# A change to a kernel

A Trainium2 kernel in raw Bass. Each change is traced through the code before it is run; then its result is given, and at the end why.

## The inputs

From the reference program:

~~~python
kernel_name = 'mk_seq_preln_d2_jaxref_r4_8d7461'
~~~

The reference program's inputs, by name, type and shape:

~~~text
L0_attn_X: float32 [8, 512, 256]
L0_attn_w_G: float32 [8, 4, 256]
L0_attn_b_G: float32 [8, 4]
L0_attn_w_K: float32 [8, 64, 256]
L0_attn_w_V: float32 [8, 64, 256]
L0_attn_w_Q: float32 [8, 64, 256]
L0_attn_w_O: float32 [512, 256]
L0_attn_init_K_rec: float32 [4, 32, 64]
L0_attn_init_V_rec: float32 [4, 32, 64]
L0_ffn_ln1_weight: float32 [256]
L0_ffn_ln1_bias: float32 [256]
L0_ffn_ln2_weight: float32 [256]
L0_ffn_ln2_bias: float32 [256]
L0_ffn_qkv_weight: float32 [384, 256]
L0_ffn_proj_weight: float32 [256, 256]
L0_ffn_router_weight: float32 [256, 8]
L0_ffn_moe_w1: float32 [8, 256, 512]
L0_ffn_moe_w2: float32 [8, 512, 256]
L1_attn_WQ: float32 [16, 16, 256]
L1_attn_WK: float32 [16, 16, 256]
L1_attn_WV: float32 [16, 16, 256]
L1_attn_WO: float32 [256, 256]
L1_attn_gamma: float32 [256]
L1_attn_beta: float32 [256]
L1_ffn_w_gate: int32 [768, 256]
L1_ffn_w_up: int32 [768, 256]
L1_ffn_w_down: int32 [256, 768]
~~~

## The kernel

This version passes the check below. Parts that the changes do not touch are left out, as marked.

~~~python
from contextlib import ExitStack
import numpy as np
import concourse.bass as bass
from concourse import mybir
F32 = mybir.dt.float32
BF16 = mybir.dt.bfloat16
I32 = mybir.dt.int32
U32 = mybir.dt.uint32
ALU = mybir.AluOpType
ACT = mybir.ActivationFunctionType
AX = mybir.AxisListType
P = 128
NB, T, D = 8, 512, 256
NT = NB * T // P
TS = T // P
KC = D // P
EPS = 1e-5
H0, E0, L0, DK = 8, 4, 32, 64
WIN = L0 + T
# ... lines 20 to 22 left out
NE, FE = 8, 512
CAP = 1280
SLOTS = NE * CAP
# ... lines 26 to 29 left out
def bc(ap, shape):
    return ap.broadcast_to(shape)
class Chain:
    def __init__(self, eng, sem, base=0):
        self.eng, self.sem, self.base, self.n = eng, sem, base, 0
    def step(self, ins):
        self.n += 1
        ins.then_inc(self.sem, 1)
        self.eng.wait_ge(self.sem, self.base + self.n)
    def mark(self, ins):
        self.n += 1
        ins.then_inc(self.sem, 1)
        return self.n
    def after(self, n):
        self.eng.wait_ge(self.sem, self.base + n)
def pass_gate(k, eng):
    eng.sem_inc(k.gates_passed, 1)
class Kernel:
    def __init__(self, nc, a, out):
        self.nc, self.a, self.out = nc, a, out
        self.n = 0
        self.finished, self.stage_sems, self.stage = [], [], None
    def sb(self, ctx, name, shape, dt=F32):
        return ctx.enter_context(self.nc.sbuf_tensor(name, shape, dt))
    def ps(self, ctx, name, shape, dt=F32):
        return ctx.enter_context(self.nc.psum_tensor(name, shape, dt))
    def sem(self, ctx, name):
        s = ctx.enter_context(self.nc.semaphore(name))
        if ctx is self.stage:
            self.stage_sems.append(s)
        return s
# ... lines 61 to 65 left out
def build(nc, a, out):
    k = Kernel(nc, a, out)
    with ExitStack() as ctx:
        k.X = k.sb(ctx, "X", [P, NT, D])
# ... lines 70 to 72 left out
        k.ident = k.sb(ctx, "ident", [P, P])
        k.ones = k.sb(ctx, "ones", [P, P])
        k.mhalf = k.sb(ctx, "mhalf", [P, NT])
        k.stored = k.sem(ctx, "out_stored")
# ... lines 77 to 79 left out
        k.xT_dram = nc.dram_tensor("x_turned", (P, KC, NB * T), F32, kind="Internal").ap()
        k.y_dram = nc.dram_tensor("expert_out", (SLOTS + P, D), F32, kind="Internal").ap()
        with ExitStack() as c1:
            k.Rec = k.sb(c1, "Rec", [P, NB, WIN, E0])
# ... lines 84 to 91 left out
        with ExitStack() as c2:
# ... lines 93 to 96 left out
            k.LG = k.sb(c2, "LG", [P, NB, TS, NE])
# ... lines 98 to 102 left out
            route(k, w)
            experts(k)
            retention(k, w)
        swiglu(k)
class RecurrenceWeights:
    def __init__(self, k, ctx):
        self.wg = k.sb(ctx, "wg", [P, KC, H0 * E0])
# ... lines 110 to 115 stand in the diff
        a = self.a
        sp.dma_start(self.wg[:, :, :], a["wg"].rearrange("(k p) n -> p k n", p=P)).then_inc(self.loaded, 16)
# ... lines 118 to 123 stand in the diff
        self.wo = k.sb(ctx, "wo", [P, 4, D])
        self.window_mask = k.sb(ctx, "window_mask", [P, E0 * 2 * L0])
        NQ = T // L0
        self.QT = [k.sb(ctx, f"QT{r}", [P, 2, NQ, 4, L0]) for r in range(2)]
        self.XS = k.sb(ctx, "XS", [P, KC, T])
        self.loaded, self.sel_loaded = k.sem(ctx, "w_weights"), k.sem(ctx, "w_sel_loaded")
        self.x_ready = k.sem(ctx, "w_x_ready")
        self.a = k.a
        self.k = k
    def load(self, sp):
        a = self.a
        sp.dma_start(self.wq[:, :, :], a["wq"].rearrange("(k p) n -> p k n", p=P)).then_inc(self.loaded, 16)
        sp.dma_start(self.wo[:, :, :], a["wo"].rearrange("(k p) n -> p k n", p=P)).then_inc(self.loaded, 16)
        sp.dma_start(self.window_mask[DK:P, :], a["mask"]).then_inc(self.loaded, 16)
        for r in range(2):
            sp.dma_start(self.QT[r][DK:P, :, :, :, :].rearrange("p g b h t -> p (g b h t)"), a["sel"]).then_inc(self.sel_loaded, 16)
    def load_turned(self, sp):
        sp.dma_start(self.XS[:, :, :], self.k.xT_dram[:, :, 0:T]).then_inc(self.x_ready, 16)
def setup(k, following):
    nc, a = k.nc, k.a
    with ExitStack() as ctx:
# ... lines 145 to 151 left out
        def _(sp):
            for n in range(NB):
                sp.dma_start(k.X[:, n * TS:(n + 1) * TS, :],
                             a["x"][n * T:(n + 1) * T, :].rearrange("(i p) c -> p i c", p=P)
                             ).then_inc(parts[n // (NB // 2)], 16)
            sp.dma_start(k.ident[:, :], a["ident"]).then_inc(const, 16)
# ... lines 158 to 160 left out
        def _(pool):
            nc.gpsimd.memset(k.mhalf[:, :], -0.5).then_inc(ones_set, 1)
            nc.gpsimd.memset(k.ones[:, :], 1.0).then_inc(ones_set, 1)
        @block.vector
        def _(dve):
            for n in range(2):
                dve.wait_ge(parts[n], 64)
                for t in range(n * NT // 2, (n + 1) * NT // 2):
                    nc.vector.bn_stats(k.BST[:, t, :], k.X[:, t, :]).then_inc(stats, 1)
def stats_steps(nc, chain, bst, mean, var, tmp, ready):
    me, mo, ve, vo = bst[:, :, 1], bst[:, :, 4], bst[:, :, 2], bst[:, :, 5]
    m1 = chain.mark(nc.vector.tensor_tensor(mean, me, mo, ALU.add))
    m2 = chain.mark(nc.vector.tensor_tensor(tmp, me, mo, ALU.subtract))
# ... lines 174 to 180 left out
    nc.vector.tensor_scalar(var, var, 1.0 / D, EPS, ALU.mult, ALU.add).then_inc(ready, 1)
class RowStats:
    def __init__(self, k, ctx):
        self.k, self.n = k, k.n
        self.tmp = k.sb(ctx, f"ln{k.n}_tmp", [P, NT])
        self.var = k.sb(ctx, f"ln{k.n}_var", [P, NT])
        k.n += 1
    def sums(self, dve):
        k = self.k
        chain = Chain(dve, k.ln_steps, self.n * 6)
        stats_steps(k.nc, chain, k.BST[:, :, :], k.mean[:, :], self.var[:, :], self.tmp[:, :], k.ln_var)
        assert chain.n == 6
# ... lines 193 to 196 left out
            k.nc.gpsimd.tensor_tensor(k.rstd[:, r], self.var[:, r], k.mhalf[:, r], ALU.pow).then_inc(k.ln_root, 1)
    def ready(self, eng, part):
        eng.wait_ge(self.k.ln_root, self.n * 2 + part + 1)
def normalise(k, dst, tile):
    return k.nc.vector.tensor_scalar(dst, k.X[:, bass.ds(tile, 1), :], k.mean[:, bass.ds(tile, 1)],
                                     k.rstd[:, bass.ds(tile, 1)], ALU.subtract, ALU.mult)
# ... lines 203 to 236 stand in the diff
        init_set = k.sem(ctx, "r_init_set")
        zero = k.sb(ctx, "zero_rows", [P, D])
# ... lines 239 to 460 stand in the diff
    QB = 32
    NQ = T // QB
    KW = 2 * L0
    SP2 = 2 * NQ
    NV = (NQ + 1 + 3) // 4
    made_at = {1: ("Q", 0), 2: ("Q", 1), 4: ("V", 0), 5: ("Q", 2), 6: ("Q", 3), 7: ("V", 1), 8: ("V", 2),
# ... lines 467 to 469 left out
    assert MADE == 8 + NV
    LAST_V = order.index(("V", NV - 1))
    scale = 1.0 / 8.0
    with ExitStack() as ctx:
        k.open_stage(ctx)
        wq, wo, window_mask, weights = w.wq, w.wo, w.window_mask, w.loaded
# ... lines 476 to 478 left out
        V = [k.sb(ctx, f"V{r}", [P, NQ + 1, DK]) for r in range(2)]
        mx = k.sb(ctx, "mx", [P, 2, 2])
        nm = k.sb(ctx, "nm", [P, 2, 2])
        sums = k.sb(ctx, "sums", [P, 4, 2])
# ... lines 483 to 510 left out
        class At:
            def __init__(self, j, s, lag):
                w = s - lag
                self.g = j * SP2 + w
                self.r, self.q = (w % SP2) // NQ, w % NQ
                self.t = j * 2 + w // NQ
                self.following = not (isinstance(self.t, int) and self.t == NB - 1)
# ... lines 518 to 527 left out
        def _(pool):
# ... lines 529 to 532 left out
            def cover(t):
                rows = k.Rec[DK:P, bass.ds(t, 1), :, :].rearrange("p a t e -> p (a t e)")
# ... lines 535 to 551 left out
        def _(pe):
# ... lines 553 to 557 left out
            def make(t, n, bank=psB, banks=1):
                what, part = order[n]
                pe.wait_ge(b_evac, t * MADE + n + 1 - min(n, banks - 1))
                if what == "Q":
                    pe.wait_ge(x_ready, t * 16 + 16)
                    pair, half = part // 2, part % 2
# ... lines 564 to 652 left out
            def turned(b):
                act.wait_ge(o_ready, b.g + 1 + 2)
                act.wait_ge(z_ready, b.t * TS + b.q // 4 + 1)
                nc.scalar.copy(YT[:, :, b.q * QB:(b.q + 1) * QB],
                               psO[b.q % 2][:, 0:P].rearrange("p (h t) -> p h t", h=4)).then_inc(y_evac, 1)
            def step(j, s, late):
                if late >= 0:
                    b = At(j, s, 0)
                    exponentials(b)
                if b3 := lagging(j, s, late, 3):
                    turned(b3)
                if late >= 0 and b.q in made_at and b.following:
                    made(b.t + 1, 1 - b.r, order.index(made_at[b.q]))
# ... lines 666 to 678 left out
            def normed(b):
                dve.wait_ge(e_done, b.g * 2 + 2 + 4)
                nc.vector.reciprocal(rs[:, b.q % 2, :], sums[:, b.q % 4, :]).then_inc(rs_done, 1)
                dve.wait_ge(rs_done, b.g + 1)
                for hg in range(2):
                    ins = nc.vector.tensor_scalar(probs[:, b.q % 4, hg, :], probs[:, b.q % 4, hg, :],
                                                  rs[:, b.q % 2, hg:hg + 1], None, ALU.mult)
                ins.then_inc(n_done, 1)
            def turned(b):
                dve.wait_ge(p_ready, b.g + 1 + 4)
                dve.wait_ge(o_ready, b.g + 1)
                nc.vector.tensor_copy(PT[:, b.q % 2, :, :, :], psP[b.q % 2][:, :, :, :]).then_inc(p_evac, 1)
# ... lines 691 to 698 left out
            def step(j, s, late):
                if late >= 0:
                    maxima(At(j, s, 0))
                if b1 := lagging(j, s, late, 1):
                    normed(b1)
                if b2 := lagging(j, s, late, 2):
                    turned(b2)
                b6 = lagging(j, s, late, 6)
                if b6 and b6.q % 4 == 3:
                    add(b6)
# ... lines 709 to 718 left out
        XN = k.sb(ctx, "p_XN", [P, TS, D])
        XT = k.sb(ctx, "p_XT", [P, KC, T])
        psT = [k.ps(ctx, f"p_psT{c}", [P, T]) for c in range(KC)]
        psQ = [k.ps(ctx, f"p_psQ{s}", [P, QKVW]) for s in range(4)]
        weights = k.sem(ctx, "p_weights")
        steps, var_ready, root = k.sem(ctx, "p_steps"), k.sem(ctx, "p_var_ready"), k.sem(ctx, "p_root")
        xn_ready, t_ready, t_evac = k.sem(ctx, "p_xn_ready"), k.sem(ctx, "p_t_ready"), k.sem(ctx, "p_t_evac")
        q_ready, q_evac = k.sem(ctx, "p_q_ready"), k.sem(ctx, "p_q_evac")
        rows = RowStats(k, ctx)
# ... lines 728 to 798 left out
    S = NB
    G = 4
# ... lines 801 to 820 left out
        AT = k.sb(ctx, "o_AT", [P, 2, KC, P])
        mean, var = k.sb(ctx, "o_mean", [P, S]), k.sb(ctx, "o_var", [P, S])
        tmp, rstd = k.sb(ctx, "o_tmp", [P, S]), k.sb(ctx, "o_rstd", [P, S])
        XN = k.sb(ctx, "o_XN", [P, 4, D])
        XT = k.sb(ctx, "o_XT", [P, 2, KC, P])
        psA = [k.ps(ctx, f"o_psA{s}", [P, KC, P]) for s in range(2)]
        psH = [k.ps(ctx, f"o_psH{s}", [P, D]) for s in range(2)]
        psT = [k.ps(ctx, f"o_psT{s}", [P, KC, P]) for s in range(2)]
        psL = k.ps(ctx, "o_psL", [P, S, NE])
        weights, steps = k.sem(ctx, "a_weights"), k.sem(ctx, "a_steps")
# ... lines 831 to 837 left out
        xn_ready, t_ready, t_evac = k.sem(ctx, "a_xn_ready"), k.sem(ctx, "a_t_ready"), k.sem(ctx, "a_t_evac")
# ... lines 839 to 922 left out
            def turned(j, s):
                pe.wait_ge(xn_ready, j * S + s + 1)
                pe.wait_ge(t_evac, (j * S + s) * KC + KC)
                for c in range(KC):
                    mm = pe.transpose(psT[s % 2][:, c, :], XN[:, s % 4, c * P:(c + 1) * P], k.ident[:, :])
                mm.then_inc(t_ready, 1)
# ... lines 929 to 1024 left out
            def normed(j, s):
                dve.wait_ge(t_ready, j * S + s + 1)
                dve.wait_ge(row_stored[s % 4], j * 32 + (s // 4 * 16 + 16))
                hs = k.HS[:, bass.ds(j + s * TS, 1), :].rearrange("p a c -> p (a c)")
                nc.vector.tensor_scalar(XN[:, s % 4, :], hs, mean[:, s:s + 1], rstd[:, s:s + 1],
                                        ALU.subtract, ALU.mult).then_inc(xn_ready, 1)
# ... lines 1031 to 1074 left out
def route(k, following):
    nc, a = k.nc, k.a
    NA = SLOTS // P
    G = 8
    NG = NT * 2 // G
    with ExitStack() as ctx:
        k.open_stage(ctx)
        before = k.sb(ctx, "before", [P, P])
# ... lines 1083 to 1088 left out
        both = k.sb(ctx, "both", [P, NT, NE])
# ... lines 1090 to 1096 left out
        place = k.sb(ctx, "place", [P, 2, NT, 2])
        row_of = k.sb(ctx, "row_of", [P, 2, G, P])
        tile_of = k.sb(ctx, "tile_of", [P, 2, G, NA])
        psR = k.ps(ctx, "o_psR", [P, NT, NE])
        psI = k.ps(ctx, "o_psI", [P, NA])
        weights, steps = k.sem(ctx, "o_weights"), k.sem(ctx, "o_steps")
# ... lines 1103 to 1203 left out
def experts(k):
    nc, a = k.nc, k.a
    CH = 2 * P
# ... lines 1207 to 1213 left out
        XT = k.sb(ctx, "e_XT", [P, 2, KC, CH])
# ... lines 1215 to 1339 left out
    def __init__(self, k, ctx):
        self.wqkv = k.sb(ctx, "n_wqkv", [P, KC, 3 * D])
        self.wo = k.sb(ctx, "n_wo", [P, KC, D])
        self.gam, self.bet = k.sb(ctx, "n_gam", [P, KC]), k.sb(ctx, "n_bet", [P, KC])
        self.rotC, self.rotS = k.sb(ctx, "rotC", [P, TS, 2 * D]), k.sb(ctx, "rotS", [P, TS, 2 * D])
        self.causal = k.sb(ctx, "causal", [P, P])
        self.carry = k.sb(ctx, "carry", [P, KC, P])
        self.group = k.sb(ctx, "group", [P, KC, H1])
        self.parity = k.sb(ctx, "parity", [P, 2])
        self.loaded = k.sem(ctx, "n_weights")
        self.a = k.a
# ... lines 1351 to 1365 left out
def retention(k, w):
    nc, a = k.nc, k.a
    with ExitStack() as ctx:
# ... lines 1369 to 1371 left out
        weights = w.loaded
        cidx = k.sb(ctx, "cidx", [P, 2, 2], U32)
        YG = k.sb(ctx, "YG", [P, 2, 2, D])
# ... lines 1375 to 1377 left out
        XN = k.sb(ctx, "n_XN", [P, 2, D])
        XT = k.sb(ctx, "n_XT", [P, 2, KC, P])
# ... lines 1380 to 1382 left out
        V = k.sb(ctx, "n_V", [P, 2, D])
        Vpar = [k.sb(ctx, f"Vpar{par}", [P, 2, D]) for par in range(2)]
        KT = k.sb(ctx, "n_KT", [P, 2, KC, P])
        QT = k.sb(ctx, "n_QT", [P, 2, KC, P])
# ... lines 1387 to 1395 left out
        spread = k.sb(ctx, "n_spread", [P, H1, DH])
        RN = k.sb(ctx, "n_RN", [P, KC, P])
        RT = k.sb(ctx, "n_RT", [P, KC, P])
# ... lines 1399 to 1404 left out
        psR, psNew = psRS[:, 0, :, :], psRS[:, 1, :, :]
        psInv, psVar = psR, psQK[:, 0:H1]
        zeroed = k.sem(ctx, "n_zeroed")
        xn_ready, xt_ready, xt_evac = k.sem(ctx, "n_xn_ready"), k.sem(ctx, "n_xt_ready"), k.sem(ctx, "n_xt_evac")
# ... lines 1409 to 1430 left out
        def stream(eng, step):
            def peeled(g):
                step(g // TS, g % TS, lambda d: 0 <= g + d < NT)
            for g in range(-3, TS):
                peeled(g)
            with eng.Fori(1, NB - 1) as i:
                for s in range(TS):
                    step(i, s, lambda d: True)
            for g in range(NT - TS, NT + 3):
                peeled(g)
        class Chunk:
            def __init__(self, i, s, lag):
                w = s + lag
                self.g, self.i, self.s, self.x = i * TS + w, i + w // TS, w % TS, w % 2
                self.pair = i * (TS // 2) + w // 2
                self.states = self.i * (TS - 1) + self.s
                self.adds = self.i * (TS - 2) + max(self.s - 1, 0)
                self.ends = self.s == TS - 1
# ... lines 1449 to 1451 left out
        def _(pe):
# ... lines 1453 to 1492 left out
            def from_state(c):
                pe.wait_ge(st_done, c.g + 2)
                for h in range(KC):
                    pe.matmul(psR[:, h, :], state[:, h, :], QT[:, c.x, h, :], start=(h == 0), stop=False,
                              skip_group_check=True)
            def from_chunk(c):
                pe.wait_ge(s_masked, c.g * 4 + 4 + 4)
                pe.wait_ge(vpar_ready, c.g + 1)
                for h in range(KC):
                    for par in range(2):
                        for r in range(4):
                            n = (h * 4 + r) * 2
                            mm = pe.matmul(psR[32 * r:32 * r + 32, h, :], Vpar[par][:, c.x, n * DH:(n + 2) * DH],
                                           ST[:, r, h, par, :], start=False, stop=(r == 3 and h == 1 and par == 1),
                                           skip_group_check=True)
# ... lines 1508 to 1533 left out
            def step(i, s, has):
                new, one, two, three = Chunk(i, s, 0), Chunk(i, s, -1), Chunk(i, s, -2), Chunk(i, s, -3)
# ... lines 1536 to 1557 left out
        def _(act):
# ... lines 1559 to 1563 left out
            act.wait_ge(weights, 16 * 10)
            act.wait_ge(zeroed, 3)
            def deviation(c):
                act.wait_ge(stat_ready, c.g + 1)
                act.wait_ge(xn_ready, c.g + 1)
                nc.scalar.activation(std[:, c.x, :], stat[:, c.x, 1:2], ACT.Sqrt, bias=eps[:, 0:1]).then_inc(std_ready, 1)
            def x_turned(c):
                act.wait_ge(xt_ready, c.g + 1)
                nc.scalar.copy(XT[:, c.x, :, :], psX[:, :, :]).then_inc(xt_evac, 1)
            def values(c):
                act.wait_ge(v_ready, c.g + 1)
                nc.scalar.copy(V[:, c.x, :], psV[:, :]).then_inc(v_evac, 1)
            def values_parted(c):
                act.wait_ge(v_evac, c.g + 2)
                for par in range(2):
                    def side(x):
                        return x.rearrange("p (g h d) -> p g h d", h=2, d=DH)[:, :, par, :]
                    ins = nc.scalar.copy(side(Vpar[par][:, c.x, :]), side(V[:, c.x, :]))
                ins.then_inc(vpar_ready, 1)
            def result_read(c):
                act.wait_ge(r_ready, c.g + 1)
                act.wait_ge(rn_ready, c.g + 1)
                nc.scalar.copy(R[:, c.x, :, :], psR[:, :, :]).then_inc(r_read, 1)
# ... lines 1587 to 1589 left out
            def inverse_spread(c):
                act.wait_ge(inverse_done, c.g + 1)
                nc.scalar.copy(spread[:, :, :], bc(inv[:, :].unsqueeze(2), [P, H1, DH])).then_inc(inv_spread, 1)
            def scaled(c):
                act.wait_ge(rn_ready, c.g + 1 + 2)
                for h in range(KC):
                    ins = nc.scalar.activation(RT[:, h, :], RN[:, h, :], ACT.Identity, bias=bet[:, h:h + 1],
                                               scale=gam[:, h:h + 1])
                ins.then_inc(rt_ready, 1)
            def keys_turned(c):
                act.wait_ge(x_ready, c.g + 2)
                for par in range(2):
                    ins = nc.scalar.activation(KT[:, par, :, :], psK[:, 0, :, :], ACT.Copy, scale=parity[:, par:par + 1])
                ins.then_inc(x_evac, 1)
            def queries_turned(c):
                nc.scalar.copy(QT[:, c.x, :, :], psK[:, 1, :, :]).then_inc(x_evac, 1)
            def step(i, s, has):
                new, one, two, three = Chunk(i, s, 0), Chunk(i, s, -1), Chunk(i, s, -2), Chunk(i, s, -3)
                if has(-3):
                    scaled(three)
# ... lines 1610 to 1617 stand in the diff
                if has(1):
                    x_turned(Chunk(i, s, 1))
                if has(-2):
                    inverse_spread(two)
# ... lines 1622 to 1627 stand in the diff
            k.clear_finished()
            pool.sem_inc(rot_ready, 1)
            pool.sem_inc(rows_used, 2)
            for par in range(2):
                nc.gpsimd.memset(Vpar[par][:, :, :], 0.0).then_inc(zeroed, 1)
            nc.gpsimd.memset(eps[:, :], EPS).then_inc(zeroed, 1)
            pool.wait_ge(zeroed, 3)
            def row(t, g):
                return t[:, bass.ds(g, 1), :].rearrange("p a c -> p (a c)")
            def gathered(c):
# ... lines 1638 to 1641 left out
                for j in range(2):
                    pool.indirect_dma_start(YG[:, c.x, j, :], None, k.y_dram[:, :],
                                            bass.IndirectOffsetOnAxis(ap=cidx[:, c.x, j:j + 1], axis=0)).then_inc(got[c.x], 16)
            def squared(c):
                pool.wait_ge(r_read, c.g + 2)
                pool.wait_ge(m_ready, c.g) if not isinstance(c.g, int) or c.g else None
                x = R[:, c.x, :, :]
                nc.gpsimd.tensor_tensor(sq[:, :, :], x, x, ALU.mult).then_inc(sq_ready, 1)
# ... lines 1650 to 1654 left out
            def step(i, s, has):
                if has(3):
                    gathered(Chunk(i, s, 3))
                if has(0):
                    rotated(Chunk(i, s, 0))
                if has(-2):
                    squared(Chunk(i, s, -2))
            stream(pool, step)
        @block.vector
        def _(dve):
# ... lines 1665 to 1669 left out
            dve.sem_inc(xn_ready, 2)
            dve.sem_inc(z_added, 3)
            dve.wait_ge(weights, 16 * 10)
# ... lines 1673 to 1685 left out
            def arrived(c, j):
# ... lines 1687 to 1690 left out
                ins = nc.vector.scalar_tensor_tensor(row(k.X, c.g), YG[:, c.x, j, :], row(k.prob, c.g)[:, j:j + 1], row(k.X, c.g),
# ... lines 1692 to 1707 left out
            def rotate(c):
# ... lines 1709 to 1711 left out
                for x in range(2):
                    def lane(y, z):
                        return y.rearrange("p (n two) -> p n two", two=2)[:, :, z]
                    ins = nc.vector.tensor_tensor(lane(m2[:, :], x), lane(psQK[:, :], 1 - x), lane(rotS[:, c.s, :], x), ALU.mult)
# ... lines 1716 to 1748 left out
            def step(i, s, has):
                new, one, two, three = Chunk(i, s, 0), Chunk(i, s, -1), Chunk(i, s, -2), Chunk(i, s, -3)
# ... lines 1751 to 1775 left out
def swiglu(k):
    nc, a = k.nc, k.a
    M = FF // P
    with ExitStack() as ctx:
# ... lines 1780 to 1782 left out
        XN = k.sb(ctx, "f_XN", [P, TS, D])
        XT = k.sb(ctx, "f_XT", [P, KC, T])
        SG = k.sb(ctx, "f_SG", [P, 2, T])
        HT = k.sb(ctx, "f_HT", [P, M, T])
        psT = [k.ps(ctx, f"f_psT{c}", [P, T]) for c in range(KC)]
        psG = [k.ps(ctx, f"f_psG{s}", [P, T]) for s in range(2)]
# ... lines 1789 to 1791 left out
        xn_ready, t_ready, t_evac = k.sem(ctx, "f_xn_ready"), k.sem(ctx, "f_t_ready"), k.sem(ctx, "f_t_evac")
        g_ready, g_done, u_done = k.sem(ctx, "f_g_ready"), k.sem(ctx, "f_g_done"), k.sem(ctx, "f_u_done")
        y_ready, y_added = k.sem(ctx, "f_y_ready"), k.sem(ctx, "f_y_added")
        rows = RowStats(k, ctx)
# ... lines 1796 to 1836 left out
        def _(act):
            act.sem_inc(t_evac, 2)
            act.sem_inc(g_done, 2)
            def turned(i):
                act.wait_ge(t_ready, i + 2)
                for c in range(KC):
                    nc.scalar.copy(XT[:, c, :], psT[c][:, :]).then_inc(t_evac, 1)
            def gates(i):
                for m in range(M):
                    act.wait_ge(g_ready, (i * M + m) * 2 + 1)
                    act.wait_ge(u_done, i * M + m + 1)
                    nc.scalar.activation(SG[:, m % 2, :], psG[m % 2][:, :], ACT.Silu, scale=QSCALE).then_inc(g_done, 1)
# ... lines 1849 to 1861 left out
        def _(dve):
# ... lines 1863 to 1867 left out
            def normed(i):
                dve.wait_ge(t_ready, i + 1)
                for u in range(TS):
                    normalise(k, XN[:, u, :], i * TS + u).then_inc(xn_ready, 1)
            def hidden(i):
                for m in range(M):
                    dve.wait_ge(g_ready, (i * M + m) * 2 + 2)
                    dve.wait_ge(g_done, i * M + m + 1 + 2)
                    dve.wait_ge(y_ready, i * TS + TS)
                    nc.vector.scalar_tensor_tensor(HT[:, m, :], psU[m % 2][:, :], QSCALE, SG[:, m % 2, :],
                                                   ALU.mult, ALU.mult).then_inc(u_done, 1)
            def add(i):
                for u in range(TS):
                    dve.wait_ge(y_ready, i * TS + u + 1 + 4)
                    x = k.X[:, bass.ds(i * TS + u, 1), :].rearrange("p a c -> p (a c)")
                    nc.vector.scalar_tensor_tensor(x, psY[u % 2][:, :], QSCALE, x, ALU.mult, ALU.add).then_inc(y_added, 1)
# ... lines 1884 to 1897 left out
def lay_out(x):
# ... lines 1899 to 1908 left out
    q, s = np.arange(32)[:, None], np.arange(64)[None, :]
    at = np.concatenate([np.broadcast_to(s, (32, 64)), np.broadcast_to((s - L0) % 64, (32, 64))])
    q = np.concatenate([q, q])
    seen = (at > q) & (at <= q + L0)
    c["mask"] = f(np.repeat(np.where(seen, 0.0, NEG).astype(np.float32), E0, axis=1))
    sel = np.zeros((2, 32, 2, T // 64, 2, 4, 32), np.float32)
    for odd in range(2):
        sel[odd, :, :, :, odd, :, :] = np.eye(32, dtype=np.float32)[:, None, None, None, :]
    c["sel"] = f(sel.reshape(64, -1))
    col = lambda v: f(v.reshape(KC, P).T)
    c["qkv1"] = f(x["L0_ffn_qkv_weight"].T)
    c["proj"] = f(x["L0_ffn_proj_weight"].T)
    c["router"] = f(x["L0_ffn_router_weight"])
    c["ln1w"], c["ln1b"] = col(x["L0_ffn_ln1_weight"]), col(x["L0_ffn_ln1_bias"])
# ... lines 1923 to 1928 stand in the diff
    c["wqkv1"] = f(np.concatenate([flat(x["L1_attn_WQ"]), flat(x["L1_attn_WK"]), flat(x["L1_attn_WV"])]).T)
    c["wo1"] = f(x["L1_attn_WO"])
    c["gamma"], c["beta"] = col(x["L1_attn_gamma"]), col(x["L1_attn_beta"])
    c["rotC"], c["rotS"], c["carry"] = decay_tables()
    heads = np.arange(KC)[None, :, None] * (P // DH) + np.arange(P)[:, None, None] // DH
    c["group"] = np.where(heads == np.arange(H1)[None, None, :], 1.0 / DH, 0.0).astype(np.float32)
    c["parity"] = (np.arange(P)[:, None] // DH % 2 == np.arange(2)[None, :]).astype(np.float32)
    c["causal"] = np.triu(np.ones((P, P), np.float32))
    c["wgu"] = f(np.concatenate([x["L1_ffn_w_gate"], x["L1_ffn_w_up"]]).T)
    c["wd"] = f(x["L1_ffn_w_down"].T)
    return c
def decay_tables():
    freq = (10.0 ** (-4.0 * (np.arange(0, DH, 2, dtype=np.float32) / np.float32(DH)))).astype(np.float32)
    angle = (np.arange(T, dtype=np.float32)[:, None] * freq[None, :]).astype(np.float64)
    gamma = 1.0 - 2.0 ** (-5.0 - np.arange(H1, dtype=np.float64))
    i = np.arange(P, dtype=np.float64)
    both = np.stack([gamma[None, :] ** i[:, None], gamma[None, :] ** -i[:, None]], axis=1)
    def spread(t):
        t = t.reshape(TS, P, 1, 1, DH).transpose(1, 0, 2, 3, 4) * both[:, None, :, :, None]
        return np.ascontiguousarray(t.reshape(P, TS, 2 * D).astype(np.float32))
# ... lines 1949 to 1970 left out
~~~

## The check

Each version is built for the chip and then run in the instruction-level simulator with its race detector on. The run must end, and the outputs must be finite and agree with the reference within bounds. A version can fail by a data race, a semaphore race, a deadlock, NaN or inf, wrong values, a read of memory that it has not written, or a refusal by the build. The simulator fills memory that was never written with NaN and refuses most reads of bytes that still belong to an earlier tile.

## Change 1, to the kernel above

~~~diff
--- before.py
+++ after.py
@@ -110,6 +110,7 @@
         self.bg = k.sb(ctx, "bg", [1, H0 * E0])
         self.wkv = k.sb(ctx, "wkv", [P, KC, H0 * P])
         self.ikv = k.sb(ctx, "ikv", [P, E0, L0])
+        self.own = k.sb(ctx, "own", [P, P // H0])
         self.loaded = k.sem(ctx, "r_weights")
         self.a = k.a
     def load(self, sp):
@@ -118,6 +119,7 @@
         sp.dma_start(self.bg[:, :], a["bg"]).then_inc(self.loaded, 16)
         sp.dma_start(self.wkv[:, :, :], a["wkv"].rearrange("(k p) n -> p k n", p=P)).then_inc(self.loaded, 16)
         sp.dma_start(self.ikv[:, :, :], a["ikv"]).then_inc(self.loaded, 16)
+        sp.dma_start(self.own[:, :], a["own"]).then_inc(self.loaded, 16)
 class WindowWeights:
     def __init__(self, k, ctx):
         self.wq = k.sb(ctx, "wq", [P, KC, H0 * DK])
@@ -203,34 +205,33 @@
 def recurrence(k, w, following):
     nc, a = k.nc, k.a
     HE = H0 * E0
-    HH = H0 // 2
-    EV = E0 - 1
-    summed_pairs = [(h, e) for h in range(H0) for e in range(EV if h < HH else EV - 1)]
-    NV = len(summed_pairs)
+    ROW = P + E0
+    GT = P // H0
+    NG = P // GT
     with ExitStack() as ctx:
         k.open_stage(ctx)
-        wg, bg, wkv, ikv, weights = w.wg, w.bg, w.wkv, w.ikv, w.loaded
+        wg, bg, wkv, ikv, own, weights = w.wg, w.bg, w.wkv, w.ikv, w.own, w.loaded
         XN = k.sb(ctx, "XN1", [P, 2, D])
         XT = k.sb(ctx, "XT1", [P, TS, KC, P])
-        eg = k.sb(ctx, "eg", [P, TS, HE])
-        G = k.sb(ctx, "G", [P, TS, HE])
-        A = k.sb(ctx, "A", [P, TS, E0])
-        gated = k.sb(ctx, "gated", [P, 2, H0 + HH, P])
-        acc = k.sb(ctx, "acc", [P, 2, E0 + 1, P])
-        gT = k.sb(ctx, "gT", [P, E0, T])
-        AT = k.sb(ctx, "AT", [P, E0, T])
-        seed = k.sb(ctx, "seed", [P, E0, L0])
-        psT = k.ps(ctx, "psT", [P, KC, P])
-        psG = k.ps(ctx, "psG", [P, TS, HE])
-        psKV = [[k.ps(ctx, f"psKV{s}{h}", [P, 4, P]) for h in range(2)] for s in range(2)]
-        psR = k.ps(ctx, "psR", [P, E0, P])
+        eg = k.sb(ctx, "eg", [P, 2, HE])
+        A = k.sb(ctx, "A", [P, 2, E0])
+        KV = k.sb(ctx, "KV", [P, 2, H0, ROW])
+        KD = k.sb(ctx, "KD", [P, 2, NG, ROW])
+        GB = k.sb(ctx, "GB", [P, 2, NG, E0, GT])
+        AT = k.sb(ctx, "AT", [P, 2, E0, P])
+        seed = k.sb(ctx, "seed", [P, 2, E0, NG])
+        psT = k.ps(ctx, "psT", [P, 2, KC, P])[:, 0, :, :]
+        psG = k.ps(ctx, "psG", [P, 4 * P])[:, 0:HE]
+        psKV = [k.ps(ctx, f"psKV{h}", [P, 4, P]) for h in range(2)]
+        psC = [k.ps(ctx, f"psC{x}", [P, E0, P]) for x in range(2)]
         psA = k.ps(ctx, "psA", [P, E0, P])
         xn_ready, t_ready, t_evac = k.sem(ctx, "r_xn_ready"), k.sem(ctx, "r_t_ready"), k.sem(ctx, "r_t_evac")
         g_ready, g_exp, g_gate = k.sem(ctx, "r_g_ready"), k.sem(ctx, "r_g_exp"), k.sem(ctx, "r_g_gate")
-        kv_ready, acc_step = k.sem(ctx, "r_kv_ready"), k.sem(ctx, "r_acc_step")
-        gated_ready, gated_step, gated_summed = k.sem(ctx, "r_gated"), k.sem(ctx, "r_gated_step"), k.sem(ctx, "r_gated_summed")
-        ra_ready, ra_evac = k.sem(ctx, "r_ra_ready"), k.sem(ctx, "r_ra_evac")
-        scan_done = k.sem(ctx, "r_scan_done")
+        kv_ready, kv_evac = k.sem(ctx, "r_kv_ready"), k.sem(ctx, "r_kv_evac")
+        dealt = [k.sem(ctx, f"r_dealt{x}") for x in range(2)]
+        gb_made, c_ready = k.sem(ctx, "r_gb_made"), k.sem(ctx, "r_c_ready")
+        a_made, a_ready, at_evac = k.sem(ctx, "r_a_made"), k.sem(ctx, "r_a_ready"), k.sem(ctx, "r_at_evac")
+        seeded, opened, scan_done = k.sem(ctx, "r_seeded"), k.sem(ctx, "r_opened"), k.sem(ctx, "r_scan_done")
         rows = RowStats(k, ctx)
         xt_stored = [k.sem(ctx, f"r_xt_stored{u}") for u in range(TS)]
         gate_step, scan_step = k.sem(ctx, "r_gate_step"), k.sem(ctx, "r_scan_step")
@@ -239,222 +240,203 @@
         zero_set, zero_stored = k.sem(ctx, "zero_set"), k.sem(ctx, "zero_stored")
         block = ctx.enter_context(nc.Block())
         def stream(eng, step):
-            def peeled(g):
-                step(g // TS, g % TS, lambda d: 0 <= g + d < NT)
-            for g in range(-TS, TS):
-                peeled(g)
+            def peeled(t):
+                step(t // TS, t % TS, lambda d: 0 <= t + d < NT)
+            for t in range(-2, TS):
+                peeled(t)
             with eng.Fori(1, NB - 1) as i:
-                for u in range(TS):
-                    step(i, u, lambda d: True)
-            for g in range(NT - TS, NT + 1):
-                peeled(g)
+                for s in range(TS):
+                    step(i, s, lambda d: True)
+            for t in range(NT - TS, NT + 2):
+                peeled(t)
+        class Tile:
+            def __init__(self, i, s, lag):
+                w = s + lag
+                self.t, self.i, self.u, self.x = i * TS + w, i + w // TS, w % TS, w % 2
+                self.pair = i * (TS // 2) + w // 2
+        def firsts(x):
+            return x.rearrange("p e (l c) -> p e l c", c=GT)[:, :, :, 0]
         @block.sync
         def _(sp):
             following.load(sp)
             for u in range(TS):
                 sp.sem_inc(xt_stored[u], 16)
-            sp.wait_ge(zero_set, 1)
-            sp.dma_start(k.y_dram[SLOTS:SLOTS + P, :], zero[:, :]).then_inc(zero_stored, 16)
-            with sp.Fori(0, NB) as i:
-                for u in range(TS):
-                    sp.wait_ge(t_evac, i * TS + u + 2)
-                    sp.dma_start(k.xT_dram[:, :, bass.ds(i * T + u * P, P)], XT[:, u, :, :]).then_inc(xt_stored[u], 16)
+            def stored(c):
+                sp.wait_ge(t_evac, c.t + 1)
+                sp.dma_start(k.xT_dram[:, :, bass.ds(c.i * T + c.u * P, P)], XT[:, c.u, :, :]).then_inc(xt_stored[c.u], 16)
+            def deal(c):
+                sp.wait_ge(kv_evac, c.t * 2 + 2 + 2)
+                sp.wait_ge(g_gate, c.t + 1 + 1)
+                sp.wait_ge(c_ready, c.t + 1)
+                for g in range(NG):
+                    sp.dma_start(KD[:, c.x, g, :], KV[g * GT:(g + 1) * GT, c.x, :, :]).then_inc(dealt[c.x], 16)
+            def step(i, s, has):
+                if has(1):
+                    stored(Tile(i, s, 1))
+                if has(0):
+                    deal(Tile(i, s, 0))
+            for t in range(-1, NT):
+                step(t // TS, t % TS, lambda d: t + d < NT and t + d >= 0)
             for u in range(TS):
                 sp.wait_ge(xt_stored[u], 16 * (NB + 1))
             following.load_turned(sp)
+            sp.wait_ge(zero_set, 1)
+            sp.dma_start(k.y_dram[SLOTS:SLOTS + P, :], zero[:, :]).then_inc(zero_stored, 16)
             sp.wait_ge(zero_stored, 16)
         @block.gpsimd
         def _(pool):
             k.clear_finished()
-            pool.sem_inc(gated_summed, 2)
             rows.roots(pool)
             nc.gpsimd.memset(zero[:, :], 0.0).then_inc(zero_set, 1)
-            pool.wait_ge(weights, 64)
+            pool.wait_ge(weights, 80)
+            pool.wait_ge(zero_set, 1)
             for n in range(NB):
                 nc.gpsimd.tensor_copy(k.Rec[:, n, 0:L0, :].rearrange("p t e -> p e t"), ikv[:, :, :]).then_inc(init_set, 1)
-            def head_sum(t, v):
-                ch = Chain(pool, gated_step, t * 2)
-                x = gated[:, v % 2, :, :]
-                pool.wait_ge(gated_ready, t * 2 + 2 + 8)
-                ch.step(nc.gpsimd.tensor_tensor(x[:, HH:H0, :], x[:, HH:H0, :], x[:, 0:HH, :], ALU.add))
-                two = x[:, HH:, :].rearrange("p (e h) c -> p e h c", e=2)
-                ch.step(nc.gpsimd.tensor_tensor(two[:, :, 0:2, :], two[:, :, 0:2, :], two[:, :, 2:4, :], ALU.add))
-                pool.wait_ge(ra_ready, t * 2 + 5)
-                nc.gpsimd.tensor_tensor(acc[:, v % 2, EV:, :], two[:, :, 0, :], two[:, :, 1, :], ALU.add).then_inc(gated_summed, 1)
-            def step(i, u, has):
+            def spread(c):
+                pool.wait_ge(dealt[c.x], c.pair * (16 * NG) + 16 * NG)
+                pool.wait_ge(c_ready, c.t + 1)
+                nc.gpsimd.tensor_tensor(GB[:, c.x, :, :, :], bc(own[:, :].unsqueeze(1).unsqueeze(1), [P, NG, E0, GT]),
+                                        bc(KD[:, c.x, :, P:].unsqueeze(3), [P, NG, E0, GT]), ALU.mult).then_inc(gb_made, 1)
+            def opened_at(c):
+                pool.wait_ge(at_evac, c.t + 1 + 1)
+                pool.wait_ge(scan_done, c.t + 1)
+                nc.gpsimd.tensor_tensor(seed[:, c.x, :, :], firsts(AT[:, c.x, :, :]), ikv[:, :, c.u * NG:(c.u + 1) * NG],
+                                        ALU.mult).then_inc(seeded, 1)
+                pool.wait_ge(seeded, c.t + 1)
+                none = zero[:, 0:E0 * NG].rearrange("p (e l) -> p e l", e=E0)
+                nc.gpsimd.tensor_tensor(firsts(AT[:, c.x, :, :]), none, none, ALU.mult).then_inc(opened, 1)
+            def step(i, s, has):
+                if has(-1):
+                    spread(Tile(i, s, -1))
                 if has(0):
-                    head_sum(i * TS + u, u)
+                    opened_at(Tile(i, s, 0))
             stream(pool, step)
         @block.tensor
         def _(pe):
-            pe.sem_inc(t_ready, 2)
-            pe.sem_inc(kv_ready, 4)
-            pe.sem_inc(ra_ready, 8)
-            pe.wait_ge(weights, 64)
-            def turned(t, v):
-                pe.wait_ge(t_evac, t + 1)
-                pe.wait_ge(xn_ready, t + 1)
-                for c in range(KC):
-                    mm = pe.transpose(psT[:, c, :], XN[:, v % 2, c * P:(c + 1) * P], k.ident[:, :])
+            pe.sem_inc(c_ready, 2)
+            pe.wait_ge(weights, 80)
+            def turned(c):
+                pe.wait_ge(xn_ready, c.t + 1)
+                pe.wait_ge(t_evac, c.t)
+                for h in range(KC):
+                    mm = pe.transpose(psT[:, h, :], XN[:, c.x, h * P:(h + 1) * P], k.ident[:, :])
                 mm.then_inc(t_ready, 1)
-            def gates(t, v):
-                pe.wait_ge(t_evac, t + 2)
-                pe.wait_ge(g_exp, t + 1)
-                for c in range(KC):
-                    pe.matmul(psG[:, v, :], XT[:, v, c, :], wg[:, c, :], start=(c == 0), stop=False)
-                pe.matmul(psG[:, v, :], k.ones[0:1, :], bg[0:1, :], start=False, stop=True).then_inc(g_ready, 1)
-            def keys_values(t, v):
-                pe.wait_ge(t_evac, t + 2)
-                pe.wait_ge(acc_step, t * NV + NV)
-                pe.wait_ge(gated_ready, t * 2 + 6)
+            def gates(c):
+                pe.wait_ge(t_evac, c.t + 1)
+                pe.wait_ge(g_exp, c.t + 1)
+                for h in range(KC):
+                    pe.matmul(psG, XT[:, c.u, h, :], wg[:, h, :], start=(h == 0), stop=False)
+                pe.matmul(psG, k.ones[0:1, :], bg[0:1, :], start=False, stop=True).then_inc(g_ready, 1)
+            def keys_values(c):
+                pe.wait_ge(t_evac, c.t + 1)
                 for half in range(2):
-                    for c in range(KC):
-                        mm = pe.matmul(psKV[v % 2][half][:, :, :], XT[:, v, c, :],
-                                       wkv[:, c, half * 512:(half + 1) * 512], start=(c == 0), stop=(c == KC - 1))
-                mm.then_inc(kv_ready, 1)
-            def sums_turned(t, v):
-                pe.wait_ge(acc_step, t * NV + 3 * NV)
-                pe.wait_ge(gated_summed, t + 3)
-                pe.wait_ge(ra_evac, t * 2 + 1)
-                for e in (0, 1, 3):
-                    pe.transpose(psR[:, e, :], acc[:, v % 2, e, :], k.ident[:, :])
-                pe.matmul(psR[:, EV - 1, :], acc[:, v % 2, EV - 1, :], k.ident[:, :], start=True, stop=False)
-                pe.matmul(psR[:, EV - 1, :], acc[:, v % 2, E0, :], k.ident[:, :], start=False, stop=True).then_inc(ra_ready, 1)
-                pe.wait_ge(ra_evac, t * 2 + 2)
+                    pe.wait_ge(kv_evac, c.t * 2 + half + 1)
+                    for h in range(KC):
+                        mm = pe.matmul(psKV[half][:, :, :], XT[:, c.u, h, :], wkv[:, h, half * 512:(half + 1) * 512],
+                                       start=(h == 0), stop=(h == KC - 1))
+                    mm.then_inc(kv_ready, 1)
+            def sums(c):
+                pe.wait_ge(gb_made, c.t + 1)
+                pe.wait_ge(scan_done, c.t + 1)
+                for g in range(NG):
+                    mm = pe.matmul(psC[c.x][:, :, g * GT:(g + 1) * GT], KD[:, c.x, g, 0:P],
+                                   GB[:, c.x, g, :, :].rearrange("p e t -> p (e t)"), start=(g == 0), stop=(g == NG - 1),
+                                   skip_group_check=True)
+                mm.then_inc(c_ready, 1)
+            def decays_turned(c):
+                pe.wait_ge(a_made, c.t + 1)
+                pe.wait_ge(at_evac, c.t + 1)
                 for e in range(E0):
-                    mm = pe.transpose(psA[:, e, :], bc(A[:, v, e:e + 1], [P, P]), k.ident[:, :])
-                mm.then_inc(ra_ready, 1)
-            def step(i, u, has):
-                g = i * TS + u
-                if has(3):
-                    turned(g + 3, (u + 3) % TS)
-                if has(2):
-                    gates(g + 2, (u + 2) % TS)
+                    mm = pe.transpose(psA[:, e, :], bc(A[:, c.x, e:e + 1], [P, P]), k.ident[:, :])
+                mm.then_inc(a_ready, 1)
+            def step(i, s, has):
+                if has(0):
+                    keys_values(Tile(i, s, 0))
                 if has(1):
-                    keys_values(g + 1, (u + 1) % TS)
-                if has(-1):
-                    sums_turned(g - 1, (u - 1) % TS)
+                    turned(Tile(i, s, 1))
+                if has(-2):
+                    sums(Tile(i, s, -2))
+                if has(1):
+                    gates(Tile(i, s, 1))
+                if has(0):
+                    decays_turned(Tile(i, s, 0))
             stream(pe, step)
         @block.scalar
         def _(act):
-            act.sem_inc(t_evac, 1)
             act.sem_inc(g_exp, 1)
-            act.sem_inc(gated_ready, 8)
-            act.sem_inc(ra_evac, 2)
-            def turned(t, v, i):
-                act.wait_ge(t_ready, t + 3)
-                act.wait_ge(kv_ready, t + 1)
-                act.wait_ge(xt_stored[v], i * 16 + 16)
-                nc.scalar.copy(XT[:, v, :, :], psT[:, :, :]).then_inc(t_evac, 1)
-            def exponential(t, v):
-                act.wait_ge(g_ready, t + 1)
-                act.wait_ge(g_gate, t + 1)
-                nc.scalar.activation(eg[:, v, :], psG[:, v, :], ACT.Exp, scale=-1.0).then_inc(g_exp, 1)
-            def gate(t, v, half):
-                if half == 1:
-                    act.wait_ge(kv_ready, t + 1 + 4)
-                    act.wait_ge(g_gate, t + 1 + 4)
-                    act.wait_ge(gated_summed, t + 1)
-                else:
-                    act.wait_ge(acc_step, t * NV + (HH * EV + 2 * NV))
-                for h in range(4 * half, 4 * half + 4):
-                    for e in (EV, EV - 1)[:1 + half]:
-                        place = h if e == EV else h + HH
-                        ins = nc.scalar.activation(gated[:, v % 2, place, :], psKV[v % 2][half][:, h % 4, :], ACT.Copy,
-                                                   scale=G[:, v, h * E0 + e:h * E0 + e + 1])
-                ins.then_inc(gated_ready, 1)
-            def sums_turned(t, v, i):
-                if v == 0:
-                    act.wait_ge(scan_done, i + 1)
-                act.wait_ge(ra_ready, t * 2 + 1 + 8)
-                nc.scalar.copy(gT[:, :, v * P:(v + 1) * P], psR[:, :, :]).then_inc(ra_evac, 1)
-                act.wait_ge(ra_ready, t * 2 + 2 + 8)
-                nc.scalar.copy(AT[:, :, v * P:(v + 1) * P], psA[:, :, :]).then_inc(ra_evac, 1)
-            def step(i, u, has):
-                g = i * TS + u
+            act.sem_inc(kv_evac, 2)
+            act.sem_inc(at_evac, 1)
+            def kept(c, half):
+                if half == 0 and not (isinstance(c.t, int) and c.t < 2):
+                    act.wait_ge(dealt[c.x], c.pair * (16 * NG))
+                act.wait_ge(kv_ready, c.t * 2 + half + 1)
+                nc.scalar.copy(KV[:, c.x, half * 4:half * 4 + 4, 0:P], psKV[half][:, :, :]).then_inc(kv_evac, 1)
+            def turned(c):
+                act.wait_ge(t_ready, c.t + 1)
+                act.wait_ge(xt_stored[c.u], c.i * 16 + 16)
+                nc.scalar.copy(XT[:, c.u, :, :], psT).then_inc(t_evac, 1)
+            def exponential(c):
+                act.wait_ge(g_ready, c.t + 1)
+                act.wait_ge(g_gate, c.t)
+                nc.scalar.activation(eg[:, c.x, :], psG, ACT.Exp, scale=-1.0).then_inc(g_exp, 1)
+            def decays(c):
+                act.wait_ge(a_ready, c.t + 1)
+                act.wait_ge(scan_done, c.t + 1)
+                nc.scalar.activation(AT[:, c.x, :, :], psA[:, :, :], ACT.Relu).then_inc(at_evac, 1)
+            def step(i, s, has):
                 if has(0):
-                    gate(g, u, 1)
-                if has(3):
-                    turned(g + 3, (u + 3) % TS, i + (u + 3) // TS)
-                if has(2):
-                    exponential(g + 2, (u + 2) % TS)
-                if has(-1):
-                    sums_turned(g - 1, (u - 1) % TS, i)
+                    kept(Tile(i, s, 0), 0)
+                    kept(Tile(i, s, 0), 1)
+                if has(1):
+                    turned(Tile(i, s, 1))
+                    exponential(Tile(i, s, 1))
                 if has(0):
-                    gate(g, u, 0)
+                    decays(Tile(i, s, 0))
             stream(act, step)
         @block.vector
         def _(dve):
-            dve.sem_inc(g_gate, 4)
-            dve.sem_inc(acc_step, 2 * NV)
-            dve.sem_inc(scan_done, 1)
+            dve.sem_inc(g_gate, 1)
+            dve.sem_inc(scan_done, 2)
             rows.sums(dve)
             rows.ready(dve, 0)
-            dve.wait_ge(weights, 64)
-            def normed(t, v):
-                dve.wait_ge(t_ready, t + 1)
-                normalise(k, XN[:, v % 2, :], t).then_inc(xn_ready, 1)
-            GATE_PARTS = 5
-            def gates(t, v, part):
-                if part > 0:
-                    dve.wait_ge(gate_step, t * 4 + part)
-                if part == 0:
-                    dve.wait_ge(g_exp, t + 2)
-                    dve.wait_ge(gated_ready, t * 2 + 2)
-                    nc.vector.tensor_scalar(G[:, v, :], eg[:, v, :], 1.0, None, ALU.add).then_inc(gate_step, 1)
-                elif part == 1:
-                    nc.vector.reciprocal(G[:, v, :], G[:, v, :]).then_inc(gate_step, 1)
-                elif part == 2:
-                    dve.wait_ge(ra_ready, t * 2 + 2)
-                    nc.vector.tensor_reduce(A[:, v, :], G[:, v, :].rearrange("p (h e) -> p e h", e=E0), AX.X,
-                                            ALU.add).then_inc(gate_step, 1)
-                elif part == 3:
-                    nc.vector.tensor_scalar(A[:, v, :], A[:, v, :], 1.0, -1.0, ALU.min, ALU.mult).then_inc(gate_step, 1)
-                else:
-                    nc.vector.tensor_scalar(A[:, v, :], A[:, v, :], 1.0, None, ALU.add).then_inc(g_gate, 1)
-            def head_sum(t, v, gates_after):
-                dve.wait_ge(kv_ready, t + 1 + 4)
-                dve.wait_ge(g_gate, t + 1 + 4)
-                dve.wait_ge(ra_ready, t * 2 + 5)
-                for n, (h, e) in enumerate(summed_pairs):
-                    if (h, e) == (HH, 0):
-                        dve.wait_ge(gated_ready, t * 2 + 1 + 8)
-                    g = G[:, v, h * E0 + e:h * E0 + e + 1]
-                    kv = psKV[v % 2][h // 4][:, h % 4, :]
-                    if h == 0:
-                        ins = nc.vector.tensor_scalar(acc[:, v % 2, e, :], kv, g, None, ALU.mult)
-                    else:
-                        dve.wait_ge(acc_step, t * NV + (summed_pairs.index((h - 1, e)) + 1 + 2 * NV))
-                        ins = nc.vector.scalar_tensor_tensor(acc[:, v % 2, e, :], kv, g, acc[:, v % 2, e, :],
-                                                             ALU.mult, ALU.add)
-                    ins.then_inc(acc_step, 1)
-                    if gates_after and n % 4 == 3:
-                        gates(t + 1, (v + 1) % TS, n // 4)
-            def scan(i):
-                ch = Chain(dve, scan_step, i * 3)
-                dve.wait_ge(ra_evac, i * 2 * TS + 2 * TS + 2)
-                gs = gT[:, :, :].rearrange("p e (l c) -> p e l c", c=T // L0)[:, :, :, 0]
-                As = AT[:, :, :].rearrange("p e (l c) -> p e l c", c=T // L0)[:, :, :, 0]
-                ch.step(nc.vector.tensor_tensor(seed[:, :, :], As, ikv[:, :, :], ALU.mult))
-                ch.step(nc.vector.tensor_tensor(gs, gs, seed[:, :, :], ALU.add))
-                ch.step(nc.vector.memset(As, 0.0))
+            dve.wait_ge(weights, 80)
+            def normed(c):
+                if isinstance(c.t, int) and c.t == TS:
+                    rows.ready(dve, 1)
+                if not (isinstance(c.t, int) and c.t < 2):
+                    dve.wait_ge(t_ready, c.t - 1)
+                normalise(k, XN[:, c.x, :], c.t).then_inc(xn_ready, 1)
+            def gates(c):
+                gate = KV[:, c.x, :, P:]
+                dve.wait_ge(g_exp, c.t + 1 + 1)
+                nc.vector.tensor_scalar(eg[:, c.x, :], eg[:, c.x, :], 1.0, None, ALU.add).then_inc(gate_step, 1)
+                if not (isinstance(c.t, int) and c.t < 2):
+                    dve.wait_ge(dealt[c.x], c.pair * (16 * NG))
+                dve.wait_ge(gate_step, c.t * 3 + 1)
+                nc.vector.reciprocal(gate, eg[:, c.x, :].rearrange("p (h e) -> p h e", e=E0)).then_inc(g_gate, 1)
+                dve.wait_ge(g_gate, c.t + 1 + 1)
+                dve.wait_ge(a_ready, c.t) if not (isinstance(c.t, int) and c.t == 0) else None
+                nc.vector.tensor_reduce(A[:, c.x, :], gate.rearrange("p h e -> p e h"), AX.X, ALU.add).then_inc(gate_step, 1)
+                dve.wait_ge(gate_step, c.t * 3 + 2)
+                nc.vector.tensor_scalar(A[:, c.x, :], A[:, c.x, :], -1.0, 1.0, ALU.mult, ALU.add).then_inc(a_made, 1)
+                dve.sem_inc(gate_step, 1)
+            def scan(c):
+                dve.wait_ge(c_ready, c.t + 1 + 2)
+                dve.wait_ge(opened, c.t + 1)
+                nc.vector.tensor_tensor(firsts(psC[c.x][:, :, :]), firsts(psC[c.x][:, :, :]), seed[:, c.x, :, :],
+                                        ALU.add).then_inc(scan_step, 1)
+                dve.wait_ge(scan_step, c.t + 1)
                 for e in range(E0):
-                    n = nc.vector.tensor_tensor_scan(k.Rec[:, bass.ds(i, 1), L0:WIN, e].rearrange("p a t -> p (a t)"),
-                                                     AT[:, e, :], gT[:, e, :], 0.0, ALU.mult, ALU.add)
-                n.then_inc(scan_done, 1)
-            def step(i, u, has):
-                g = i * TS + u
-                if isinstance(g, int) and g == 0:
-                    rows.ready(dve, 1)
-                if has(4):
-                    normed(g + 4, u)
+                    out = k.Rec[:, bass.ds(c.i, 1), L0 + c.u * P:L0 + (c.u + 1) * P, e].rearrange("p a t -> p (a t)")
+                    scan = nc.vector.tensor_tensor_scan(out, AT[:, c.x, e, :], psC[c.x][:, e, :], 0.0, ALU.mult, ALU.add)
+                scan.then_inc(scan_done, 1)
+            def step(i, s, has):
                 if has(0):
-                    head_sum(g, u, has(1))
-                elif has(1):
-                    for part in range(GATE_PARTS):
-                        gates(g + 1, (u + 1) % TS, part)
-                if u == 0 and has(-1):
-                    scan(i - 1)
+                    gates(Tile(i, s, 0))
+                if has(2):
+                    normed(Tile(i, s, 2))
+                if has(-2):
+                    scan(Tile(i, s, -2))
             stream(dve, step)
 def window_attention(k, w):
     nc, a = k.nc, k.a
@@ -1610,8 +1592,6 @@
                 if has(-1):
                     queries_turned(one)
                     values_parted(one)
-                if has(2):
-                    deviation(Chunk(i, s, 2))
                 if has(-2):
                     result_read(two)
                     root_of(two)
@@ -1622,6 +1602,8 @@
                 if has(0):
                     keys_turned(new)
                     values(new)
+                if has(2):
+                    deviation(Chunk(i, s, 2))
             stream(act, step)
         @block.gpsimd
         def _(pool):
@@ -1923,6 +1905,7 @@
     c["ln2w"], c["ln2b"] = col(x["L0_ffn_ln2_weight"]), col(x["L0_ffn_ln2_bias"])
     c["w1"], c["w2"] = f(x["L0_ffn_moe_w1"]), f(x["L0_ffn_moe_w2"])
     c["before"] = np.triu(np.ones((P, P), np.float32), 1)
+    c["own"] = f(np.kron(np.eye(P // H0, dtype=np.float32), np.ones((H0, 1), np.float32)))
     c["iota"] = f(np.tile(np.arange(P, dtype=np.float32), (P, 1)))
     c["token"] = f(np.arange(NB * T, dtype=np.float32).reshape(NT, P).T)
     flat = lambda w: w.reshape(D, D)
~~~

### Trace

1. Hunks in order.
 - `RecurrenceWeights` gains `own` [128, 16], with one more load on `r_weights`.
 - `recurrence` drops the head sums on VectorE and GpSimd. It adds `KV` and `KD` [P,2,8,132], `GB`, and two-slot `A`, `eg`, `AT` and `seed`. PSUM becomes `psT`, `psG`, `psKV[2]`, `psC[2]` and `psA`. Several semaphores and all five engine streams are new.
 - Retention: `deviation(Chunk(i, s, 2))` moves to the end of the ScalarE step.
 - `lay_out` gains `c["own"]`.

2. Space and weights. Old buffers were eg 512, G 512, A 64, gated 12288, acc 5120, gT 8192, AT 8192 and seed 512, or 35392 B per partition. New ones are 256+32+8448+8448+4096+4096+256, plus own 64, or 25696 B. PSUM: `psT` [P,2,2,128] is 2048 B, `psG` 2048, `psKV` two banks, `psC` two, `psA` one, so seven of eight, each buffer alone in its bank. Loads on `r_weights` are wg, bg, wkv, ikv and own: 5×16 = 80, which matches every `wait_ge(weights, 80)`.

3. Arithmetic. GT = 16, NG = 8, ROW = 132. `KD[:, x, g, :]` takes 16 partitions of 8×132 and lays them as 128 rows of 132, so KD partition = token*8 + head. `kron(eye(16), ones((8,1)))` gives own[p, t] = 1 for p//8 == t, the same order. `GB` = own × gate, and the matmul contracts (token, head) into [channel, e, 16 tokens] at columns g*16. The old code reset every T//L0 = 16 columns, the same as `c=GT`; `ikv[:, :, c.u*8:(c.u+1)*8]` holds that tile's eight seeds. Old A was 1 − min(sum, 1); new is Relu(1 − sum), which is equal. The initial 0.0 per tile is harmless because column 0 of each tile has decay 0.

4. Can eight matmuls share one `psC` bank with `start=(g == 0)`? By the Trainium skill's PSUM page, the first clears the bank's bits and later ones overwrite where bits are clear. Columns are disjoint: e*128 + g*16..+15. This closes. VectorE then adds the seeds with one PSUM input, one SBUF input and a 4-byte output, which is legal.

5. Operands. The `spread` multiply has three free dims: KD strides 132, 1, 0; own 0, 0, 1; GB contiguous. All are SBUF on GpSimd. The deal DMA has source [16,8,132] and destination [128,132]: 16896 elements each, each stepping partitions only in dim 0, so the mis-addressing of a later partition step does not apply. The Trainium skill does not say whether a builder demands equal shapes; this stays a small risk.

6. Index helper. `Tile(-1, 2, 2)` at t=-2: w=4, t=0, i=0, u=0, x=0. At t=33, `Tile(8, 1, -2)`: w=-1, t=31, i=7, u=3, x=1, pair=15. Ranges −2..3, the Fori over i=1..6, and 28..33 reach scan(31), sums(31) and spread(31). The SP range −1..31 gives stored 0..31 and deal 0..31.

7. KV and KD slots. At t=2, `kept` waits `dealt[0]` ≥ 128, which is all eight DMAs of deal(0). `deal(t)` waits `kv_evac` ≥ 2t+4 (initial 2, so both halves of t), `g_gate` ≥ t+2 (initial 1, so reciprocal(t)) and `c_ready` ≥ t+1 (initial 2, so sums(t-2)). Could DMAs of two tiles mix on one `dealt[x]`? deal(t) needs sums(t-2), which needs `gb_made`, which needs the full count for t-2. Every wait therefore sees a complete round, and both readers of KD have finished.

8. KV has two writers, ScalarE in columns 0:128 and VectorE in 128:132; the bytes are disjoint and both are waited on by deal. VectorE rewrites its gate columns only after the `dealt[c.x]` wait.

9. AT, seed, psC. `decays(t)` waits `scan_done` ≥ t+1 with initial 2: scan(t-2) is done, so AT[x] is free. GpSimd waits `at_evac` ≥ t+2 (decays(t)), reads the first columns into seed, waits `seeded`, then zeroes them from `zero`, itself written before `zero_set` 1. scan(t) waits `opened` ≥ t+1 and `c_ready` ≥ t+3 (sums(t)). sums(t) waits scan(t-2) for the bank. No two engines share a psC bank.

10. The rest. XN[x]: normed(t) waits `t_ready` ≥ t-1, so transpose t-2 is done. psT: turned(t) waits `t_evac` ≥ t. XT[u]: ScalarE has seen `kv_ready` and `g_ready` of older tiles plus `xt_stored` ≥ 16i+16. eg: exponential(t) waits `g_gate` ≥ t, reciprocal(t-2). A: reduce waits `a_ready` ≥ t, stronger than needed. psG and psA are held by `g_exp` and `at_evac`. Waits of 0 at tile 0 pass at once.

11. `gate_step`: two instruction increments and one `sem_inc` per tile. The `sem_inc` follows the wait for 3t+2, giving 3t+3; the next wait 3t+4 needs the next tensor_scalar. `scan_step` rises once per tile. Same-engine read-after-write pairs each have a wait.

12. Deadlock search for step t. PE: keys(t), turned(t+1), sums(t-2), gates(t+1), decays_turned(t). ScalarE: kept(t), turned(t+1), exponential(t+1), decays(t). VectorE: gates(t), normed(t+2), scan(t-2). GpSimd: spread(t-1), opened(t). SP: stored(t+1), deal(t). VectorE gates(t) needs exponential(t) and decays_turned(t-1), both step t-1. sums(t-2) needs spread(t-2), GpSimd step t-1, which needs deal(t-2). decays(t) needs scan(t-2), which needs sums(t-2), earlier on PE and independent of decays(t). exponential(t+1) needs PE gates(t+1), behind sums(t-2). spread(t-1) needs deal(t-1), which needs gates(t-1) and sums(t-3). No edge leads back. At t=0, deal(0) needs `c_ready` ≥ 1, given by the initial 2.

13. Row stats: `rows.ready(dve, 1)` comes before normed(4), as before. Store end: 16+8*16 = 144 = `16 * (NB + 1)` before `load_turned`.

14. Retention move. `deviation(t+2)` waits only `stat_ready` and `xn_ready`. Later issue could close a cycle only if VectorE needs `std_ready` of t+2 before work that ScalarE needs for a call now ahead of it in the step, such as `inverse_spread(t-2)`, `keys_turned(t)` or `values(t)`. VectorE's step order is left out. No data hazard appears, since the same waits guard `std`.

15. Weighing. The riskiest new access is the deal DMA overwriting KD; `sp.wait_ge(c_ready, c.t + 1)` closes it. Residual risks are the unseen VectorE order in retention and the reshaping DMA. The forecast is that the version should pass.

Verdict before the run: it passes the check (chance of passing: 77 in 100).

### Result

The version passed the check. It also gave the right result on a Trainium2 chip.

## Why change 1 passed

A near version failed with a data race:

~~~text
PsumBankConflict: PSUM bank conflict (core 0): Activation READ(psA) and the earlier DVE READ(psA) both use PSUM bank 6, partitions 0-31, and nothing orders them: the earlier instruction is DVE instruction #47 and engine Activation is only synchronized with DVE instructions through #45.
[cut]
~~~

From that version to this one (the hunks that bear on the fault; 3 others are left out):

~~~diff
--- before.py
+++ after.py
@@ -298,5 +300,10 @@
             def opened_at(c):
                 pool.wait_ge(at_evac, c.t + 1 + 1)
-                nc.gpsimd.memset(firsts(AT[:, c.x, :, :]), 0.0).then_inc(opened, 1)
+                pool.wait_ge(scan_done, c.t + 1)
+                nc.gpsimd.tensor_tensor(seed[:, c.x, :, :], firsts(AT[:, c.x, :, :]), ikv[:, :, c.u * NG:(c.u + 1) * NG],
+                                        ALU.mult).then_inc(seeded, 1)
+                pool.wait_ge(seeded, c.t + 1)
+                none = zero[:, 0:E0 * NG].rearrange("p (e l) -> p e l", e=E0)
+                nc.gpsimd.tensor_tensor(firsts(AT[:, c.x, :, :]), none, none, ALU.mult).then_inc(opened, 1)
             def step(i, s, has):
                 if has(-1):
@@ -340,5 +347,4 @@
                 pe.wait_ge(a_made, c.t + 1)
                 pe.wait_ge(at_evac, c.t + 1)
-                pe.wait_ge(seeded, c.t + 1)
                 for e in range(E0):
                     mm = pe.transpose(psA[:, e, :], bc(A[:, c.x, e:e + 1], [P, P]), k.ident[:, :])
@@ -391,5 +397,4 @@
         def _(dve):
             dve.sem_inc(g_gate, 1)
-            dve.sem_inc(seeded, 1)
             dve.sem_inc(scan_done, 2)
             rows.sums(dve)
@@ -416,15 +421,10 @@
                 nc.vector.tensor_scalar(A[:, c.x, :], A[:, c.x, :], -1.0, 1.0, ALU.mult, ALU.add).then_inc(a_made, 1)
                 dve.sem_inc(gate_step, 1)
-            def seeds(c):
-                dve.wait_ge(a_ready, c.t + 1)
-                nc.vector.scalar_tensor_tensor(seed[:, c.x, :, :], firsts(psA[:, :, :]), 0.0,
-                                               ikv[:, :, c.u * NG:(c.u + 1) * NG], ALU.max, ALU.mult).then_inc(seeded, 1)
             def scan(c):
                 dve.wait_ge(c_ready, c.t + 1 + 2)
-                dve.wait_ge(seeded, c.t + 1 + 1)
+                dve.wait_ge(opened, c.t + 1)
                 nc.vector.tensor_tensor(firsts(psC[c.x][:, :, :]), firsts(psC[c.x][:, :, :]), seed[:, c.x, :, :],
                                         ALU.add).then_inc(scan_step, 1)
                 dve.wait_ge(scan_step, c.t + 1)
-                dve.wait_ge(opened, c.t + 1)
                 for e in range(E0):
                     out = k.Rec[:, bass.ds(c.i, 1), L0 + c.u * P:L0 + (c.u + 1) * P, e].rearrange("p a t -> p (a t)")
@@ -438,6 +438,4 @@
                 if has(-2):
                     scan(Tile(i, s, -2))
-                if has(0):
-                    seeds(Tile(i, s, 0))
             stream(dve, step)
 def window_attention(k, w):
~~~

`psA` sits alone in a bank, written by TensorE and needed twice: for the decays in `AT` and for the reset-column values in `seed`. The delicate point is who reads it. Now only ScalarE does, in `nc.scalar.activation(AT[:, c.x, :, :], psA[:, :, :], ACT.Relu)`. GpSimd builds `seed` from the SBUF copy, after `pool.wait_ge(at_evac, c.t + 1 + 1)`, and `dve.wait_ge(opened, c.t + 1)` holds `scan` until both `seed` and the zeroed columns are done. TensorE refills `psA` only after `pe.wait_ge(at_evac, c.t + 1)`.

The near version's `seeds` read `firsts(psA[:, :, :])` on VectorE after `a_ready`, the same event that releases ScalarE's `decays`. Its `seeded` and `at_evac` waits on TensorE protected the VectorE and the ScalarE read from the next write, but nothing ordered the reads against each other. The message names exactly these two: "Activation READ(psA) and the earlier DVE READ(psA)". DVE #47 is likely the tile-0 `seeds`.

The deciding rule comes from the message and the Trainium skill's PSUM page: two engines on one bank and quadrant must be ordered, reads against reads included. That page reports such read pairs as chip errors returning mostly wrong data; the near version on a chip is not run.

The trace in hindsight. The forecast was right. Steps 9 and 10 come nearest the cause: step 9 has GpSimd read `AT` after `at_evac`, and step 10 says "psG and psA are held by `g_exp` and `at_evac`". Neither says that ScalarE is the sole reader of `psA`, and step 15 named the deal DMA as riskiest. Step 9 is false in "No two engines share a psC bank": TensorE writes each one, and VectorE reads and writes it, in turns kept by `c_ready` and `scan_done`. The sums of 35392 B and 25696 B, the seven banks and the 144 recount correctly. Step 5's doubt about unequal DMA shapes is settled: the build takes them and the chip result is right. Step 14 rested on the left-out VectorE order in `retention`; the pass shows no deadlock there.

To carry over. When a PSUM result feeds two consumers, list every engine that touches its bank, reads included, and look for a wait between each pair; a shared ready semaphore and a guard on the next matmul write do not order two readers.
